# A change to a kernel

A Trainium2 kernel in raw Bass. Each change is traced through the code before it is run; then its result is given, and at the end why.

## The inputs

From the reference program:

~~~python
kernel_name = 'mk_decoder_postln_d1_seqx_r4_b80d73'
~~~

The reference program's inputs, by name, type and shape:

~~~text
x: float32 [2, 1024, 256]
ctx_1024: float32 [2, 64, 256]
mask_BxS2_ik0: int32 [2, 64]
L0_attn_qkv_w: float32 [768, 256]
L0_attn_qkv_b: float32 [768]
L0_attn_out_w: float32 [256, 256]
L0_attn_out_b: float32 [256]
L0_xattn_Wq: float32 [256, 256]
L0_xattn_Wk: float32 [256, 256]
L0_xattn_Wv: float32 [256, 256]
L0_xattn_Wo: float32 [256, 256]
L0_ffn_router_w: float32 [256, 16]
L0_ffn_router_b: float32 [16]
L0_ffn_w1: float32 [16, 256, 512]
L0_ffn_b1: float32 [16, 512]
L0_ffn_w2: float32 [16, 512, 256]
L0_ffn_b2: float32 [16, 256]
~~~

## The kernel

This version passes the check below. Parts that the changes do not touch are left out, as marked.

~~~python
from contextlib import ExitStack
import concourse.bass as bass
from concourse import mybir
from concourse.alu_op_type import AluOpType as ALU
F32 = mybir.dt.float32
F32R = mybir.dt.float32r
I32 = mybir.dt.int32
U32 = mybir.dt.uint32
ACT = mybir.ActivationFunctionType
AX = mybir.AxisListType
ds = bass.ds
P = 128
B, S, D = 2, 1024, 256
KD = D // P
NT = B * S // P
TPB = S // P
HEADS, DK, SK = 16, 16, 64
HPC = P // DK
PAIRS = HEADS // 2
VW = DK + 1
LG = PAIRS * 2 * VW
E, K, I = 16, 4, 512
KI = I // P
CAP = B * S
SLOT = 256
RW = D + 16
NOWHERE = B * S * K
NSTEP = (B * S * K) // SLOT + E - 1
SUM_BANKS = 5
# ... lines 30 to 38 stand in the diff
def freed(t):
    return t + 1
def upto(t, ahead):
    return min(t + ahead, NT - 1) if isinstance(t, int) else t + ahead
def pipeline(eng, n, stages):
    depth = max(skew for skew, _ in stages)
    first = depth + depth % 2 + 2
    pairs = (n - first) // 2
    def static(t):
        for skew, fn in stages:
            if 0 <= t - skew < n:
                fn(t - skew, (t - skew) % 2, (t - skew) // 2)
    for t in range(first):
        static(t)
    if pairs > 0:
        with eng.Fori(first // 2, first // 2 + pairs) as i:
            for q in range(2):
                for skew, fn in stages:
                    par = (q - skew) % 2
                    half = (q - skew - par) // 2
                    fn(i * 2 + (q - skew), par, i + half)
    for t in range(first + 2 * max(pairs, 0), n + depth):
        static(t)
def decoder_layer(nc, x, ctx, mask, qkv_w, qkv_b, out_w, out_b, wq, wk, wv, wo,
# ... lines 63 to 65 left out
    x_rows = x.rearrange("b s d -> (b s) d")
# ... lines 67 to 69 left out
    with ExitStack() as stack:
        names = []
        def sem(name):
            return stack.enter_context(nc.semaphore(name))
        def count(name):
            s = sem(name)
# ... lines 76 to 79 left out
        ps = stack.enter_context(nc.psum_tensor("ps", [P, 8, 512], F32))
        ident = sb("ident", [P, P])
        ones = sb("ones", [P, P])
# ... lines 83 to 87 left out
        x_all = sb("x_all", [P, NT, D])
# ... lines 89 to 96 left out
        xs = sb("xs", [P, 2, D])
# ... lines 98 to 104 left out
        def sbe(name, shape, dt=F32):
            return sb(name, shape, dt, early)
        a_h, a_l = sbe("a_h", [P, KD, D], F32R), sbe("a_l", [P, KD, D], F32R)
        wvo_h, wvo_l = sbe("wvo_h", [P, KD, D], F32R), sbe("wvo_l", [P, KD, D], F32R)
        zeros = sbe("zeros", [P, 1, RW])
        home_i = sbe("home_i", [P, 2, K], I32)
        blk = sbe("blk", [P, HPC])
        mask_i = sbe("mask_i", [P, B, SK], I32)
        keep = sbe("keep", [P, B, SK])
        hide = sbe("hide", [1, B, SK])
        hide_r = sbe("hide_r", [1, B, HPC, SK], F32R)
        one_r = sbe("one_r", [1, P], F32R)
        rb = sbe("rb", [P, E])
        rw = sbe("rw", [P, KD, E])
        bq = sbe("bq", [P, KD])
        bv = sbe("bv", [P, KD])
        bo = sbe("bo", [P, D])
        u = sbe("u", [P, KD])
# ... lines 123 to 133 stand in the diff
        cq = sbe("cq", [P, 2, KD, P])
        cpT = sbe("cpT", [P, PAIRS, P])
        nmax = sbe("nmax", [P, 2])
        nmaxs = sbe("nmaxs", [P, 2])
        rsum = sbe("rsum", [P, 2])
        rinv = sbe("rinv", [P, 2])
# ... lines 140 to 163 left out
        def sbs(name, shape, dt=F32):
            return sb(name, shape, dt, setup)
        n_qkv = sbs("n_qkv", [P, 3 * KD, D])
        n_out = sbs("n_out", [P, KD, D])
        n_x = sbs("n_x", [P, 4, KD, D])
        n_ctx = sbs("n_ctx", [P, D])
        aoT = sbs("aoT", [P, KD, D])
        wkT = sbs("wkT", [P, KD, D])
        wvT = sbs("wvT", [P, KD, D])
# ... lines 173 to 179 stand in the diff
        late = ExitStack()
        def sbl(name, shape, dt=F32):
            return sb(name, shape, dt, late)
        ends = sbl("ends", [P, E])
        ntile = sbl("ntile", [P, E])
        cnt = sbl("cnt", [P, E])
# ... lines 186 to 206 left out
        gat = sbl("gat", [P, NT, K, D])
        acc = sbl("acc", [P, 2, K, D])
        ot = sbl("ot", [P, 2, D])
        shT = sbl("shT", [E, NT, P])
        wy = sbl("wy", [P, 2, D])
# ... lines 212 to 222 stand in the diff
        mx = count("mx"); mxs = count("mxs"); ex = count("ex"); tp = count("tp"); pth = count("pth"); ptl = count("ptl")
        o_ps = count("o_ps"); ri = count("ri"); res = count("res"); bns = count("bns"); bna = count("bna")
        var = count("var"); rst = count("rst"); x1 = count("x1"); x1k = count("x1k")
        t1 = count("t1"); x1c = count("x1c")
        cq_ps = count("cq_ps"); cqc = count("cqc"); cs_ps = count("cs_ps"); first_ok = sem("first_ok"); causal_ok = sem("causal_ok")
# ... lines 228 to 236 left out
        sc_dma = [[sem(f"sc_dma{p}{r}") for r in range(K)] for p in range(2)]
        tb = sem("tb"); tb_ps = sem("tb_ps"); tb_dve = sem("tb_dve")
        f_x = [sem("f_x0"), sem("f_x1")]; f_w1 = [sem("f_w10"), sem("f_w11")]
        f_w2 = [sem("f_w20"), sem("f_w21")]; f_b1 = [sem("f_b10"), sem("f_b11")]; lsh = count("lsh")
# ... lines 241 to 243 left out
        st_y = [[sem(f"st_y{p}{c}") for c in range(2)] for p in range(2)]
        hm = count("hm"); hmon = count("hmon"); hmrow = count("hmrow")
        wyk = count("wyk"); wsm = count("wsm"); sh_pe = sem("sh_pe"); sh_act = sem("sh_act"); eb = sem("eb"); xb = sem("xb"); shift_ok = count("shift_ok")
        g_dma = [sem("g_dma0"), sem("g_dma1")]
        ac = [count(f"ac{r}") for r in range(K)]
        ebns = count("ebns"); ebna = count("ebna"); evar = count("evar"); erst = count("erst"); eo = count("eo")
        st_o = [sem("st_o0"), sem("st_o1")]
        def mm3(pe, o, ah, al, bh, bl, first, last):
            pe.matmul(o, ah, bh, start=first, stop=False)
            pe.matmul(o, ah, bl, start=False, stop=False)
            return pe.matmul(o, al, bh, start=False, stop=last)
        f = lambda ap: ap.bitcast(F32)
# ... lines 256 to 273 stand in the diff
                             zeros[:].broadcast_to([P, 8, RW])).then_inc(ld_zero, 16)
            sp.dma_start(xg_dram[E * CAP:E * CAP + SLOT, :].rearrange("(p c) d -> p c d", p=P),
                         zeros[:].broadcast_to([P, SLOT // P, RW])).then_inc(ld_zero, 16)
            sp.wait_ge(tb, 1)
            for p in range(2):
                for r in range(K):
                    sp.wait_ge(sc_dma[p][r], 16 * (NT // 2))
            def load_step(t, p, k):
                rx = sp.value_load(tab[0:1, ds(t, 1)], min_val=0, max_val=E * CAP)
                re = sp.value_load(tab[1:2, ds(t, 1)], min_val=0, max_val=E - 1)
                sp.wait_ge(gt, freed(t))
                sp.wait_ge(hm, freed(t))
                sp.dma_start(xg[:, p], xg_dram[ds(rx, SLOT), :].rearrange("(c p) d -> p c d", p=P)).then_inc(f_x[p], 16)
                sp.wait_ge(w1h, freed(t))
                sp.wait_ge(w1l, freed(t))
                sp.dma_start(w1f[:, p], w1_rows[ds(re * D, D), :].rearrange("(k p) h -> p k h", p=P)).then_inc(f_w1[p], 16)
                sp.wait_ge(w2h, freed(t))
                sp.wait_ge(w2l, freed(t))
                sp.dma_start(w2f[:, p], w2_rows[ds(re * I, I), :].rearrange("(p j) d -> p j d", j=KI)).then_inc(f_w2[p], 16)
                sp.wait_ge(gel, freed(t))
                sp.sem_inc(passed, 1)
                sp.dma_start(b1f[:, p], b1[ds(re, 1), :].rearrange("o (p j) -> (o p) j", j=KI)).then_inc(f_b1[p], 16)
            pipeline(sp, NSTEP, [(0, load_step)])
            for p in range(2):
                for c in range(2):
                    sp.wait_ge(st_y[p][c], 16 * ((NSTEP + 1 - p) // 2))
            def load_results(t, p, k):
                if not (isinstance(t, int) and t < 2):
                    sp.wait_ge(g_dma[p], 16 * k)
                sp.dma_start(gat[:, ds(t, 1)].rearrange("p a r d -> p (a r d)"),
                             yg_dram[ds(t * P * K, P * K), :].rearrange("(p r) d -> p (r d)", r=K)).then_inc(g_dma[p], 16)
            pipeline(sp, NT, [(0, load_results)])
            for p in range(2):
# ... lines 307 to 313 stand in the diff
            pool.memset(mhalf[:], -0.5).then_inc(c_pool, 1)
            pool.memset(trie[:], 1.0).then_inc(c_pool, 1)
            pool.iota(iota16i[:], [[1, E]], base=0, channel_multiplier=0).then_inc(c_pool, 1)
            pool.iota(thr_i[:], [[SLOT, CAP // SLOT]], base=0, channel_multiplier=0).then_inc(c_pool, 1)
# ... lines 318 to 343 stand in the diff
            def keep_x1(t, p, k):
                pool.wait_ge(x1, done(t))
                pool.tensor_copy(x_all[:, ds(t, 1), :], xs[:, ds(p, 1), :]).then_inc(x1k, 1)
            pipeline(pool, NT, [(0, root), (0, keep_x1)])
            def causal(t, p, k):
                if isinstance(t, int) and t < B:
                    pool.wait_ge(first_ok, t + 1)
                    pool.affine_select(prob[:, p].rearrange("p (h k) -> p h k", k=SK), prob[:, p].rearrange("p (h k) -> p h k", k=SK),
                                       [[0, HEADS], [-1, SK]], ALU.is_ge, HIDDEN, base=0, channel_multiplier=1).then_inc(causal_ok, 1)
# ... lines 353 to 355 left out
            def dispatch(t, p, k):
# ... lines 357 to 359 left out
                pool.sem_inc(passed, 1)
# ... lines 361 to 364 left out
            pool.wait_ge(ld_zero, 16 * (E * CAP // (8 * P) + 1))
            pipeline(pool, NT, [(1, causal), (3, root2), (6, dispatch)])
            def split_w2(t, p, k):
                pool.wait_ge(w2h, done(t))
                pool.wait_ge(yps, freed(t))
                pool.tensor_tensor(w2_l[:, p], w2f[:, p], f(w2_h[:, p]), ALU.subtract).then_inc(w2l, 1)
            def results(t, p, k):
                pool.wait_ge(yok, done(t))
                pool.wait_ge(hmrow, done(t))
                pool.sem_inc(passed, 1)
# ... lines 375 to 378 left out
            pipeline(pool, NSTEP, [(3, results), (0, split_w2)])
# ... lines 380 to 382 left out
            def first_term(t, p, k):
                pool.wait_ge(wyk, done(t))
                pool.wait_ge(ac[1], freed(t))
                pool.tensor_tensor(wsum_x[:, ds(p, 1)], wy[:, ds(p, 1)], x_all[:, ds(t, 1), :], ALU.add).then_inc(wsm, 1)
            pool.wait_ge(xb, NT // 2)
            pipeline(pool, NT, [(3, root3), (0, first_term)])
        @block.tensor
        def _(pe):
            def turn(bank, w):
                for kc in range(KD):
                    for ko in range(KD):
# ... lines 394 to 408 stand in the diff
                                   n_qkv[:, KD + ko], start=ko == 0, stop=ko == KD - 1)
            mm.then_inc(c_mm, 1)
            pe.wait_ge(c_dve, 1)
            for kc in range(KD):
                for ko in range(KD):
# ... lines 414 to 420 stand in the diff
            for kc in range(KD):
                for ko in range(KD):
# ... lines 423 to 429 stand in the diff
                                   start=ki == 0, stop=ki == KD - 1)
            mm.then_inc(c_mm, 1)
            for b in range(B):
                for ki in range(KD):
                    mm = pe.matmul(ps[:, 2, b * D:(b + 1) * D], cT2[:, ki, b].rearrange("p a k -> p (a k)"),
                                   wvT[:, ki], start=ki == 0, stop=ki == KD - 1)
# ... lines 436 to 459 stand in the diff
                pe.wait_ge(ql, freed(k) + 1)
                for jc in range(KD):
                    for ic in range(KD):
                        mm = mm3(pe, ps[:, 6, jc * 2 * P:(jc + 1) * 2 * P],
                                 a_h[:, ic, jc * P:(jc + 1) * P], a_l[:, ic, jc * P:(jc + 1) * P],
                                 xT_h[:, ic, ds(t * P, 2 * P)], xT_l[:, ic, ds(t * P, 2 * P)], ic == 0, ic == KD - 1)
                mm.then_inc(q_ps, 1)
            def scores(t, p, k):
# ... lines 468 to 471 left out
                for jc in range(KD):
                    for kh in range(2):
                        mm = mm3(pe, ps[:, 2 * p + kh, :], q_h[:, jc, p], q_l[:, jc, p],
                                 xT_h[:, jc, ds(b * S + kh * 512, 512)], xT_l[:, jc, ds(b * S + kh * 512, 512)],
                                 jc == 0, jc == KD - 1)
                mm.then_inc(s_ps, 1)
            def turn_p(t, p, k):
                pe.wait_ge(ex, done(t))
                pe.wait_ge(ptl, freed(t) + 1)
                for kt in range(TPB):
                    mm = pe.transpose(ps[:, 4 + kt // 4, (kt % 4) * P:(kt % 4 + 1) * P],
                                      prob[:, p, kt * P:(kt + 1) * P], ident[:])
                mm.then_inc(tp, 1)
            def attend(t, p, k):
# ... lines 486 to 489 left out
                for kt in range(TPB):
                    mm = mm3(pe, ps[:, 7, 0:D], pT_h[:, kt], pT_l[:, kt],
                             v_h[:, ds(b * TPB + kt, 1), :].rearrange("p a d -> p (a d)"),
                             v_l[:, ds(b * TPB + kt, 1), :].rearrange("p a d -> p (a d)"), kt == 0, kt == TPB - 1)
                mm.then_inc(o_ps, 1)
            def turn_x1(t, p, k):
                pe.wait_ge(x1, done(t))
                for kc in range(KD):
                    mm = pe.transpose(ps[:, 7, D + kc * P:D + (kc + 1) * P], xs[:, p, kc * P:(kc + 1) * P], ident[:])
# ... lines 499 to 505 stand in the diff
                    for ic in range(KD):
                        mm = pe.matmul(ps[:, 4, oc * P:(oc + 1) * P], wqT[:, ic, oc * P:(oc + 1) * P],
                                       x1T[:, ic, ds(p * S + k * P, P)], start=ic == 0, stop=ic == KD - 1)
                mm.then_inc(cq_ps, 1)
            def cscores(t, p, k):
                pe.wait_ge(cqc, done(t))
                pe.wait_ge(csub, freed(t) + 1)
                for hc in range(KD):
                    pe.matmul(ps[:, hc], cq[:, p, hc], kb[:, p * KD + hc].rearrange("p h k -> p (h k)"), start=True, stop=False)
                    mm = pe.matmul(ps[:, hc], one_r[:], hide_r[:, p].rearrange("p h k -> p (h k)"), start=False, stop=True)
                mm.then_inc(cs_ps, 1)
            def cturn_p(t, p, k):
                pe.wait_ge(cex, done(t))
                pe.wait_ge(cpc, freed(t) + 1)
                for g in range(PAIRS):
                    mm = pe.transpose(ps[:, 2 + g // 4, (g % 4) * P:(g % 4 + 1) * P],
                                      prob[:, p, g * P:(g + 1) * P], ident[:])
                mm.then_inc(ctp, 1)
            def cattend(t, p, k):
# ... lines 525 to 528 left out
                for g in range(PAIRS):
                    mm = pe.matmul(ps[:, 5, g * 2 * VW:(g + 1) * 2 * VW], cpT[:, g], vb[:, p, g], start=True, stop=True)
# ... lines 531 to 560 left out
            def positions(t, p, k):
# ... lines 562 to 565 left out
                pe.matmul(ps[:, 7, D + E:D + 2 * E], ones[:], mk[:, p], start=True, stop=True).then_inc(pos_ps, 1)
# ... lines 567 to 574 left out
            pe.wait_ge(ld_b2, 16)
# ... lines 576 to 582 left out
            for m in range(NT // 2):
                pe.wait_ge(sh_act, m // 2 + 1)
                if m == 2:
                    pe.wait_ge(tb_dve, TABLE_STEPS)
                    pe.transpose(ps[0:2, 7, 0:NSTEP], tabf[:], ident[0:NSTEP, 0:NSTEP]).then_inc(tb_ps, 1)
# ... lines 588 to 602 left out
            def up(t, p, k):
# ... lines 604 to 607 left out
                for j in range(KI):
                    for kc in range(KD):
                        mm = mm3(pe, ps[:, 2 + 2 * p + j // 2, (j % 2) * SLOT:(j % 2 + 1) * SLOT],
                                 w1_h[:, p, kc, j::KI], w1_l[:, p, kc, j::KI], gT_h[:, p, kc], gT_l[:, p, kc],
                                 kc == 0, kc == KD - 1)
                mm.then_inc(hps, 1)
            def down(t, p, k):
# ... lines 615 to 618 left out
                for c in range(2):
                    for j in range(KI):
                        mm = mm3(pe, ps[:, 6 + p, c * D:(c + 1) * D], h_h[:, p, j, c * P:(c + 1) * P],
                                 h_l[:, p, j, c * P:(c + 1) * P], w2_h[:, p, j], w2_l[:, p, j], j == 0, j == KI - 1)
                mm.then_inc(yps, 1)
            pipeline(pe, NSTEP, [(0, turn_g), (1, up), (2, down)])
        @block.scalar
        def _(act):
            for kc in range(KD):
                for dst, base in ((bq, 0), (bv, 2 * D)):
                    act.dma_start(dst[:, kc:kc + 1], qkv_b[base + kc * P:base + (kc + 1) * P].rearrange("(p o) -> p o", o=1)).then_inc(ld_c, 16)
            act.dma_start(bo[:], out_b.rearrange("(o d) -> o d", o=1).broadcast_to([P, D])).then_inc(ld_c, 16)
            act.dma_start(mask_i[:].rearrange("p b k -> p (b k)"),
                          mask.rearrange("b k -> (b k)").rearrange("(o n) -> o n", o=1).broadcast_to([P, B * SK])).then_inc(ld_c, 16)
            act.dma_start(rb[:], router_b.rearrange("(o e) -> o e", o=1).broadcast_to([P, E])).then_inc(ld_c, 16)
# ... lines 634 to 656 stand in the diff
                act.wait_ge(q_ps, done(k))
                act.wait_ge(s_ps, freed(t) + 1)
                for jc in range(KD):
                    ins = act.activation(q_h[:, jc].rearrange("p a c -> p (a c)"), ps[:, 6, jc * 2 * P:(jc + 1) * 2 * P], ACT.Identity,
                                         bias=u[:, jc:jc + 1])
                ins.then_inc(qh, 1)
            def p_high(t, p, k):
                act.wait_ge(tp, done(t))
                act.wait_ge(o_ps, freed(t) + 1)
                act.activation(pT_h[:].rearrange("p k c -> p (k c)"), ps[:, 4:6].rearrange("p b c -> p (b c)"),
                               ACT.Copy).then_inc(pth, 1)
# ... lines 668 to 674 left out
            def x1_turned(t, p, k):
                act.wait_ge(t1, done(t))
                act.activation(x1T[:, :, ds(t * P, P)], ps[:, 7, D:2 * D].rearrange("p (k c) -> p k c", c=P),
                               ACT.Copy).then_inc(x1c, 1)
            pipeline(act, NT, [(2, p_high), (3, x1_turned), (0, q_high), (1, exps)])
            def q_out(t, p, k):
                act.wait_ge(cq_ps, done(t))
                act.wait_ge(cs_ps, freed(t))
                act.activation(cq[:, p].rearrange("p k c -> p (k c)"), ps[:, 4, 0:D], ACT.Copy).then_inc(cqc, 1)
            def p_out(t, p, k):
                act.wait_ge(ctp, done(t))
                act.wait_ge(co_ps, freed(t) + 1)
                act.activation(cpT[:].rearrange("p k c -> p (k c)"), ps[:, 2:4].rearrange("p b c -> p (b c)"),
                               ACT.Copy).then_inc(cpc, 1)
            def o_out(t, p, k):
                act.wait_ge(cot, done(t))
                act.wait_ge(cy, freed(t) + 1)
                act.activation(oT[:].rearrange("p k c -> p (k c)"), ps[:, 6, 0:D], ACT.Copy).then_inc(coc, 1)
# ... lines 693 to 695 left out
            def x2_turned(t, p, k):
                act.wait_ge(t2, done(t))
                act.wait_ge(lg_ps, freed(t))
                act.activation(x2T[:, p].rearrange("p k c -> p (k c)"), ps[:, 6, D:2 * D], ACT.Copy).then_inc(x2t, 1)
            def keep_x2(t, p, k):
                act.wait_ge(x2, done(t))
                act.activation(x_all[:, ds(p * TPB + k, 1), :], xs[:, ds(p, 1), :], ACT.Copy).then_inc(x2k, 1)
            def pack(t, p, k):
# ... lines 704 to 707 left out
                act.sem_inc(passed, 1)
                act.activation(xd[:, p, :, 0:D], x_all[:, ds(p * TPB + k, 1), :].broadcast_to([P, K, D]), ACT.Copy).then_inc(xdc, 1)
# ... lines 710 to 713 left out
            for g in range(NT // 4):
                act.wait_ge(sh_pe, g + 1)
                act.activation(shT[:, 4 * g:4 * g + 4].rearrange("e t c -> e (t c)"), ps[0:E, g % 2], ACT.Copy).then_inc(sh_act, 1)
            def y_out(t, p, k):
# ... lines 718 to 721 left out
                act.activation(yb[:, p].rearrange("p c d -> p (c d)"), ps[:, 6 + p], ACT.Copy).then_inc(yok, 1)
            def g_high(t, p, k):
                act.wait_ge(gt, done(t))
                act.wait_ge(hps, freed(t))
                act.activation(gT_h[:, p].rearrange("p k c -> p (k c)"), ps[:, p], ACT.Copy).then_inc(gth, 1)
            def gelus(t, p, k):
# ... lines 728 to 731 left out
                for j in range(KI):
                    ins = act.activation(hf[:, p, j], ps[:, 2 + 2 * p + j // 2, (j % 2) * SLOT:(j % 2 + 1) * SLOT],
                                         ACT.Gelu, bias=b1f[:, p, j:j + 1])
                ins.then_inc(gel, 1)
            def h_high(t, p, k):
                act.wait_ge(gel, done(t))
                act.wait_ge(yps, freed(t))
                act.activation(h_h[:, p], hf[:, p], ACT.Copy).then_inc(hh, 1)
            pipeline(act, NSTEP, [(3, y_out), (0, g_high), (1, gelus), (1, h_high)])
            def weighted(t, p, k):
                act.wait_ge(g_dma[p], 16 * k + 16)
                act.wait_ge(wsm, freed(t))
                act.activation(wy[:, p], gat[:, ds(t, 1), 0].rearrange("p a d -> p (a d)"), ACT.Copy,
                               scale=wts_all[:, ds(t, 1), 0:1].rearrange("p a r -> p (a r)")).then_inc(wyk, 1)
# ... lines 746 to 750 left out
            def store_out(t, p, k):
                act.wait_ge(eo, done(t))
                act.dma_start(out_rows[ds(t * P, P), :], ot[:, p]).then_inc(st_o[p], 16)
            pipeline(act, NT, [(0, weighted), (3, out_norm), (3, store_out)])
        @block.vector
        def _(dve):
            n = [0]
            def step(ins):
                n[0] += 1
                ins.then_inc(c_dve, 1)
            def low(o, src, hi):
                step(dve.tensor_tensor(o, src, f(hi), ALU.subtract))
# ... lines 763 to 768 stand in the diff
            dve.wait_ge(c_pe, 6)
# ... lines 770 to 791 stand in the diff
            assert n[0] == VO_OK, n[0]
# ... lines 793 to 824 stand in the diff
                dve.wait_ge(s_bn, done(t))
                dve.sem_inc(passed, 1)
                dve.bn_aggr(mv[:, p], bn[:, p]).then_inc(s_ag, 1)
                dve.wait_ge(s_ag, done(t))
# ... lines 829 to 835 stand in the diff
                dve.tensor_reduce(nmax[:, p:p + 1], ps[:, 2 * p:2 * p + 2].rearrange("p b c -> p (b c)"), AX.X, ALU.max).then_inc(mx, 1)
                dve.wait_ge(mx, done(t))
                dve.tensor_scalar(nmaxs[:, p:p + 1], nmax[:, p:p + 1], -1.0 / 16.0, None, ALU.mult).then_inc(mxs, 1)
            def q_low(t, p, k):
                if p:
                    return
                dve.wait_ge(qh, done(k))
                dve.wait_ge(s_ps, freed(t) + 1)
                for jc in range(KD):
                    ins = dve.scalar_tensor_tensor(q_l[:, jc].rearrange("p a c -> p (a c)"), ps[:, 6, jc * 2 * P:(jc + 1) * 2 * P], u[:, jc:jc + 1],
                                                   f(q_h[:, jc].rearrange("p a c -> p (a c)")), ALU.add, ALU.subtract)
                ins.then_inc(ql, 1)
            def p_low(t, p, k):
                dve.wait_ge(pth, done(t))
                dve.wait_ge(o_ps, freed(t) + 1)
                dve.tensor_tensor(pT_l[:].rearrange(flat), ps[:, 4:6].rearrange("p b c -> p (b c)"), f(pT_h[:].rearrange(flat)),
                                  ALU.subtract).then_inc(ptl, 1)
            def finish(t, p, k):
# ... lines 854 to 857 left out
                dve.scalar_tensor_tensor(yres[:, p], ps[:, 7, 0:D], rinv[:, p:p + 1],
                                         x_all[:, ds(t, 1), :].rearrange("p a d -> p (a d)"), ALU.mult, ALU.add).then_inc(res, 1)
                dve.wait_ge(t1, freed(t))
                dve.wait_ge(x1k, freed(t))
                norm(t, p, yres[:, p], xs[:, p], res, bns, bna, var, rst, x1)
# ... lines 863 to 874 left out
            def sub_max(t, p, k):
                dve.wait_ge(cmx, done(t))
                dve.wait_ge(ctp, freed(t))
                dve.tensor_tensor(prob[:, p].rearrange(heads, k=SK), scored(t, p),
                                  hmax[:, p].unsqueeze(2).broadcast_to([P, HEADS, SK]), ALU.subtract).then_inc(csub, 1)
            pv = ps[:, 5, 0:PAIRS * 2 * VW].rearrange("p (h c) -> p h c", c=VW)
            def head_inv(t, p, k):
                dve.wait_ge(co_ps, done(t))
                dve.reciprocal(hinv[:, p].unsqueeze(2), pv[:, :, DK:VW]).then_inc(cinv, 1)
            def head_norm(t, p, k):
                dve.wait_ge(cinv, done(t))
                dve.wait_ge(cot, freed(t))
                dve.tensor_tensor(octx[:, p].rearrange("p (h d) -> p h d", d=DK), pv[:, :, 0:DK],
                                  hinv[:, p].unsqueeze(2).broadcast_to([P, HEADS, DK]), ALU.mult).then_inc(co, 1)
            def residual2(t, p, k):
                dve.wait_ge(cy, done(t))
                dve.tensor_tensor(yres[:, p], ps[:, 7, 0:D],
                                  x_all[:, ds(p * TPB + k, 1), :].rearrange("p a d -> p (a d)"), ALU.add).then_inc(cres, 1)
# ... lines 893 to 895 left out
            def aggr2(t, p, k):
                dve.wait_ge(cbns, done(t))
                dve.sem_inc(passed, 1)
                dve.bn_aggr(mv[:, p], bn[:, p]).then_inc(cbna, 1)
            def var2(t, p, k):
                dve.wait_ge(cbna, done(t))
                dve.tensor_scalar(ve[:, p:p + 1], mv[:, p, 1:2], EPS, None, ALU.add).then_inc(cvar, 1)
            def norm2(t, p, k):
# ... lines 904 to 906 left out
                dve.tensor_scalar(xs[:, p], yres[:, p], mv[:, p, 0:1], rstd[:, p:p + 1], ALU.subtract, ALU.mult).then_inc(x2, 1)
            def logits_out(t, p, k):
                dve.wait_ge(lg_ps, done(t))
                dve.wait_ge(co_ps, done(upto(t, 2)))
                dve.tensor_tensor(lg[:, p], ps[:, 5, LG:LG + E], rb[:], ALU.add).then_inc(lgb, 1)
# ... lines 912 to 917 left out
            def router_probs(t, p, k):
                dve.wait_ge(lin, done(t))
                dve.tensor_scalar(rp[:, p], lexp[:, p], linv[:, p:p + 1], None, ALU.mult).then_inc(lpr, 1)
            def largest(t, p, k):
                dve.wait_ge(lpr, done(t))
                dve.sem_inc(passed, 1)
                dve.max(mx8[:, p], rp[:, p]).then_inc(l8, 1)
            def chosen(t, p, k):
                dve.wait_ge(l8, done(t))
                dve.sem_inc(passed, 1)
                dve.max_index(ix8[:, p], mx8[:, p], rp[:, p]).then_inc(li8, 1)
                dve.tensor_reduce(wsum[:, p:p + 1], mx8[:, p, 0:K], AX.X, ALU.add).then_inc(lws, 1)
# ... lines 930 to 934 left out
                dve.tensor_tensor(oh[:, p], iota16[:].unsqueeze(1).broadcast_to([P, K, E]),
                                  ixf[:, p].unsqueeze(2).broadcast_to([P, K, E]), ALU.is_equal).then_inc(loh, 1)
                dve.wait_ge(lwi, done(t))
                dve.tensor_scalar(wts_all[:, ds(p * TPB + k, 1), :].rearrange("p a r -> p (a r)"), mx8[:, p, 0:K], winv[:, p:p + 1],
                                  None, ALU.mult).then_inc(lw, 1)
                dve.wait_ge(loh, done(t))
                dve.wait_ge(pos_ps, freed(t))
                dve.tensor_reduce(mk[:, p], oh[:, p].rearrange("p r e -> p e r"), AX.X, ALU.add).then_inc(lmk, 1)
            def all_shares(t, p, k):
                dve.wait_ge(lmk, done(t))
                dve.scalar_tensor_tensor(shares[:, ds(p * TPB + k, 1), :].rearrange("p a e -> p (a e)"), rp[:, p], winv[:, p:p + 1],
                                         mk[:, p], ALU.mult, ALU.mult).then_inc(lsh, 1)
            def rows_of(t, p, k):
# ... lines 948 to 950 left out
                dve.tensor_tensor(pos[:, p], ps[:, 7, D:D + E], carry[:], ALU.add).then_inc(lpos, 1)
            def next_rows(t, p, k):
                dve.wait_ge(pos_ps, done(t))
                dve.tensor_tensor(carry[:], ps[:, 7, D + E:D + 2 * E], carry[:], ALU.add).then_inc(lcar, 1)
            def pick_rows(t, p, k):
                dve.wait_ge(lpos, done(t))
                dve.tensor_tensor(ohp[:, p], oh[:, p], pos[:, p].unsqueeze(1).broadcast_to([P, K, E]), ALU.mult).then_inc(lohp, 1)
            def slots(t, p, k):
                dve.wait_ge(lohp, done(t))
                dve.tensor_reduce(slotf[:, p], ohp[:, p], AX.X, ALU.add).then_inc(lsl, 1)
            def indices(t, p, k):
# ... lines 962 to 966 left out
                dve.tensor_scalar(xd[:, p, :, D], xd[:, p, :, D], -float(P * K), None, ALU.add).then_inc(dest, 1)
# ... lines 968 to 971 left out
            def tstep(ins):
                m[0] += 1
                ins.then_inc(tb_dve, 1)
# ... lines 975 to 997 left out
            for m in range(NT // 2):
                dve.wait_ge(eb, m + 1)
                pair = x_all[:, 2 * m:2 * m + 2].rearrange("p a d -> p (a d)")
                dve.tensor_tensor(pair, ps[:, 2 + m % SUM_BANKS], pair, ALU.add).then_inc(xb, 1)
            def split_w1(t, p, k):
# ... lines 1003 to 1006 left out
                dve.tensor_tensor(w1_l[:, p], w1f[:, p], f(w1_h[:, p]), ALU.subtract).then_inc(w1l, 1)
# ... lines 1008 to 1019 left out
            def g_low(t, p, k):
                dve.wait_ge(gth, done(t))
                dve.wait_ge(hps, freed(t))
                dve.tensor_tensor(gT_l[:, p].rearrange(flat), ps[:, p], f(gT_h[:, p].rearrange(flat)), ALU.subtract).then_inc(gtl, 1)
            def h_low(t, p, k):
                dve.wait_ge(hh, done(t))
                dve.wait_ge(yps, freed(t))
                dve.tensor_tensor(h_l[:, p], hf[:, p], f(h_h[:, p]), ALU.subtract).then_inc(hl, 1)
            def home_rows(t, p, k):
# ... lines 1029 to 1032 left out
                dve.tensor_scalar(home_row[:, p], home_on[:, p], -1.0, float(NOWHERE), ALU.mult, ALU.add).then_inc(hmrow, 1)
            pipeline(dve, NSTEP, [(1, w2_high), (3, home_rows), (2, home_further), (0, home_in), (0, g_low), (0, split_w1), (1, h_low)])
            def term(r):
                def add(t, p, k):
# ... lines 1037 to 1045 left out
                    dve.scalar_tensor_tensor(acc[:, p, r], gat[:, ds(t, 1), r].rearrange("p a d -> p (a d)"),
                                             wts_all[:, ds(t, 1), r:r + 1].rearrange("p a r -> p (a r)"),
                                             prev, ALU.mult, ALU.add).then_inc(ac[r], 1)
# ... lines 1049 to 1052 left out
            def aggr3(t, p, k):
                dve.wait_ge(ebns, done(t))
                dve.sem_inc(passed, 1)
                dve.bn_aggr(mv[:, p], bn[:, p]).then_inc(ebna, 1)
            def var3(t, p, k):
                dve.wait_ge(ebna, done(t))
                dve.tensor_scalar(ve[:, p:p + 1], mv[:, p, 1:2], EPS, None, ALU.add).then_inc(evar, 1)
            def shift3(t, p, k):
                dve.wait_ge(erst, done(t))
                dve.scalar_tensor_tensor(shift[:, p:p + 1], mv[:, p, 0:1], -1.0, rstd[:, p:p + 1], ALU.mult, ALU.mult).then_inc(shift_ok, 1)
# ... lines 1063 to 1080 left out
~~~

## The check

Each version is built for the chip and then run in the instruction-level simulator with its race detector on. The run must end, and the outputs must be finite and agree with the reference within bounds. A version can fail by a data race, a semaphore race, a deadlock, NaN or inf, wrong values, a read of memory that it has not written, or a refusal by the build. The simulator fills memory that was never written with NaN and refuses most reads of bytes that still belong to an earlier tile. The race detector takes semaphore waits and drains, with what follows from them, as order. Queue order serves between TensorE's matmuls and transposes, except in the row-tile case below; on another engine it does not order a compute instruction's write after an earlier compute instruction's read, whatever the distance. It also counts as data races, when nothing orders them, two engines on one PSUM bank and 32-partition quadrant, reads included; two matmuls from different row tiles of one tiling mode into one bank and quadrant; and two Pool instructions in which different Q7 cores both read or both write the same 16 partitions, the cores being counted from each operand's start partition. A wait on an engine's compute instruction covers its earlier compute instructions. Most reads of SBUF or PSUM bytes last written under another tensor's name are refused, padding included.

## Change 1, to the kernel above

~~~diff
--- before.py
+++ after.py
@@ -30,9 +30,9 @@
 EPS = 1e-5
 NEG = -10000.0
 HIDDEN = NEG * 4.0
-POOL_SETUP = 21
+POOL_SETUP = 19
 TABLE_STEPS = 14
-VO_OK, SETUP_DVE = 18, 29
+KEEP_OK, VO_OK, SETUP_DVE = 2, 13, 15
 BIAS = 2
 def done(t):
     return t + 1 + BIAS
@@ -123,11 +123,14 @@
         vo = sbe("vo", [P, D])
         wqT = sbe("wqT", [P, KD, D])
         woT = sbe("woT", [P, KD, D])
+        x_in = sbe("x_in", [P, 2, 2, D])
+        kt = sbe("kt", [P, KD, P])
+        v_sb = sbe("v_sb", [P, B, D])
         kb = sbe("kb", [P, B * KD, HPC, SK])
         vb = sbe("vb", [P, B, PAIRS, 2 * VW])
         xT_h, xT_l = sbe("xT_h", [P, KD, B * S], F32R), sbe("xT_l", [P, KD, B * S], F32R)
         v_h, v_l = sbe("v_h", [P, NT, D], F32R), sbe("v_l", [P, NT, D], F32R)
-        sT_h, sT_l = sbe("sT_h", [P, 2, KD, P], F32R), sbe("sT_l", [P, 2, KD, P], F32R)
+        sT_h, sT_l = sbe("sT_h", [P, 2, KD, 2, P], F32R), sbe("sT_l", [P, 2, KD, 2, P], F32R)
         q_h, q_l = sbe("q_h", [P, KD, 2, P], F32R), sbe("q_l", [P, KD, 2, P], F32R)
         prob = sbe("prob", [P, 2, S])
         pT_h, pT_l = sbe("pT_h", [P, TPB, P], F32R), sbe("pT_l", [P, TPB, P], F32R)
@@ -173,7 +176,6 @@
         cT = sbs("cT", [P, KD, P])
         cT2 = sbs("cT2", [P, KD, B, 2, SK])
         bvr = sbs("bvr", [P, KD, P])
-        kt = sbs("kt", [P, KD, P])
         setup.close()
         x1T = sbe("x1T", [P, KD, B * S])
         early.close()
@@ -212,11 +214,11 @@
         wsum_x = sbl("wsum_x", [P, 2, D])
         shift = sbl("shift", [P, 2])
         late.close()
-        ld_w = sem("ld_w"); ld_wx = sem("ld_wx"); ld_c = sem("ld_c"); ld_zero = sem("ld_zero"); ld_b2 = sem("ld_b2")
+        ld_out = sem("ld_out"); ld_qkv = sem("ld_qkv"); ld_wx = sem("ld_wx"); ld_c = sem("ld_c"); ld_zero = sem("ld_zero"); ld_b2 = sem("ld_b2")
         ld_x = [sem("ld_x0"), sem("ld_x1")]
         c_pool = sem("c_pool"); c_dve = sem("c_dve"); c_pe = sem("c_pe"); c_act = sem("c_act")
         passed = sem("passed")
-        c_mm = sem("c_mm"); z_ok = sem("z_ok")
+        c_mm = sem("c_mm"); ident_0 = sem("ident_0"); ident_ok = sem("ident_ok"); mask_ok = sem("mask_ok"); kv_ok = sem("kv_ok"); z_ok = sem("z_ok")
         xT_ps = count("xT_ps"); sTh = count("sTh"); sTl = count("sTl"); v_ps = count("v_ps")
         vh = count("vh"); vl = count("vl"); xres = count("xres"); xTh = count("xTh"); xTl = count("xTl")
         q_ps = count("q_ps"); qh = count("qh"); ql = count("ql"); s_ps = count("s_ps")
@@ -256,18 +258,18 @@
         block = stack.enter_context(nc.Block())
         @block.sync
         def _(sp):
-            for s in names:
-                sp.sem_inc(s, BIAS)
-            sp.dma_start(n_qkv[:], qkv_w.rearrange("(k p) c -> p k c", p=P)).then_inc(ld_w, 16)
-            sp.dma_start(n_out[:], out_w.rearrange("(k p) c -> p k c", p=P)).then_inc(ld_w, 16)
+            sp.dma_start(n_out[:], out_w.rearrange("(k p) c -> p k c", p=P)).then_inc(ld_out, 16)
+            sp.dma_start(n_qkv[:], qkv_w.rearrange("(k p) c -> p k c", p=P)).then_inc(ld_qkv, 16)
             for n, w in enumerate((wq, wk, wv, wo)):
                 sp.dma_start(n_x[:, n], w.rearrange("(k p) c -> p k c", p=P)).then_inc(ld_wx, 16)
             sp.dma_start(n_ctx[:], ctx.rearrange("b s d -> (b s) d")).then_inc(ld_wx, 16)
+            for s in names:
+                sp.sem_inc(s, BIAS)
             def load_x(t, p, k):
                 sp.wait_ge(xT_ps, freed(t))
                 sp.wait_ge(xres, freed(t))
-                sp.dma_start(xs[:, p], x_rows[ds(t * P, P), :]).then_inc(ld_x[p], 16)
-            pipeline(sp, NT, [(0, load_x)])
+                sp.dma_start(x_in[:, p], x_rows[ds(t * 2 * P, 2 * P), :].rearrange("(a p) d -> p a d", p=P)).then_inc(ld_x[p], 16)
+            pipeline(sp, NT // 2, [(0, load_x)])
             sp.wait_ge(z_ok, 1)
             with sp.Fori(0, E * CAP // (8 * P)) as i:
                 sp.dma_start(xg_dram[ds(i * (8 * P), 8 * P), :].rearrange("(p c) d -> p c d", c=8),
@@ -307,7 +309,9 @@
                 sp.wait_ge(st_o[p], 16 * (NT // 2))
         @block.gpsimd
         def _(pool):
-            pool.memset(ident[:], 0.0).then_inc(c_pool, 1)
+            pool.memset(ident[:], 0.0).then_inc(ident_0, 1)
+            pool.wait_ge(ident_0, 1)
+            pool.affine_select(ident[:], ident[:], [[-1, P]], ALU.not_equal, 1.0, base=0, channel_multiplier=1).then_inc(ident_ok, 1)
             pool.memset(ones[:], 1.0).then_inc(c_pool, 1)
             pool.memset(tri[:], 1.0).then_inc(c_pool, 1)
             pool.memset(blk[:], 1.0).then_inc(c_pool, 1)
@@ -318,26 +322,47 @@
             pool.iota(sid_i[:], [[1, 1]], base=0, channel_multiplier=1).then_inc(c_pool, 1)
             pool.memset(xd[:], 0.0).then_inc(c_pool, 1)
             pool.iota(home_i[:], [[-TPB * P * K, 2], [-1, K]], base=NOWHERE + P * K, channel_multiplier=-K).then_inc(c_pool, 1)
-            pool.wait_ge(c_pool, 11)
-            pool.affine_select(ident[:], ident[:], [[-1, P]], ALU.not_equal, 1.0, base=0, channel_multiplier=1).then_inc(c_pool, 1)
+            pool.wait_ge(c_pool, 10)
             pool.affine_select(tri[:], tri[:], [[1, P]], ALU.is_gt, 0.0, base=0, channel_multiplier=-1).then_inc(c_pool, 1)
             pool.affine_select(blk[:], blk[:], [[-DK, HPC]], ALU.is_ge, 0.0, base=0, channel_multiplier=1).then_inc(c_pool, 1)
             pool.affine_select(trie[:], trie[:], [[1, E], [-1, E]], ALU.is_ge, 0.0, base=0, channel_multiplier=0).then_inc(c_pool, 1)
-            pool.wait_ge(c_pool, 15)
+            pool.wait_ge(c_pool, 13)
             pool.affine_select(blk[:], blk[:], [[DK, HPC]], ALU.is_ge, 0.0, base=DK - 1, channel_multiplier=-1).then_inc(c_pool, 1)
             pool.tensor_copy(iota16[:], iota16i[:]).then_inc(c_pool, 1)
             pool.tensor_copy(thr[:], thr_i[:]).then_inc(c_pool, 1)
             pool.tensor_copy(sid[:], sid_i[:]).then_inc(c_pool, 1)
             pool.tensor_copy(xd[:, :, :, D], home_i[:]).then_inc(c_pool, 1)
-            pool.wait_ge(c_pool, 20)
+            pool.wait_ge(c_pool, 18)
             pool.tensor_scalar(carry[:], iota16[:], float(CAP), 0.0, ALU.mult, ALU.add).then_inc(c_pool, 1)
             pool.memset(zeros[:], 0.0).then_inc(z_ok, 1)
+            pool.memset(vb[:], 0.0).then_inc(mask_ok, 1)
+            pool.wait_ge(c_dve, KEEP_OK)
+            pool.tensor_scalar(hide[:], keep[0:1], -1.0, -HIDDEN, ALU.add, ALU.mult).then_inc(mask_ok, 1)
+            pool.tensor_copy(one_r[:], ones[0:1]).then_inc(mask_ok, 1)
+            pool.wait_ge(mask_ok, 3)
+            for b in range(B):
+                pool.tensor_copy(hide_r[:, b], hide[:, b].unsqueeze(1).broadcast_to([1, HPC, SK])).then_inc(mask_ok, 1)
             def residual(t, p, k):
                 if isinstance(t, int) and t == 0:
                     pool.wait_ge(c_dve, VO_OK)
                 pool.wait_ge(ld_x[p], 16 * k + 16)
-                pool.tensor_tensor(x_all[:, ds(t, 1), :], xs[:, ds(p, 1), :], vo[:].unsqueeze(1), ALU.add).then_inc(xres, 1)
-            pipeline(pool, NT, [(0, residual)])
+                pool.tensor_tensor(x_all[:, ds(t * 2, 2), :], x_in[:, p], vo[:].unsqueeze(1).broadcast_to([P, 2, D]), ALU.add).then_inc(xres, 1)
+            pipeline(pool, NT // 2, [(0, residual)])
+            pool.wait_ge(c_dve, SETUP_DVE)
+            kv = 0
+            def kv_step(ins, kv):
+                ins.then_inc(kv_ok, 1)
+                pool.wait_ge(kv_ok, kv + 1)
+                return kv + 1
+            for b in range(B):
+                for hc in range(KD):
+                    kv = kv_step(pool.tensor_tensor(kb[:, b * KD + hc], kt[:, hc, b * SK:(b + 1) * SK].unsqueeze(1).broadcast_to([P, HPC, SK]),
+                                                    blk[:].unsqueeze(2).broadcast_to([P, HPC, SK]), ALU.mult), kv)
+                for a in range(2):
+                    rows = slice(a * SK, (a + 1) * SK)
+                    kv = kv_step(pool.tensor_copy(vb[rows, b, :, a * VW:a * VW + DK],
+                                                  v_sb[rows, b].rearrange("p (g h d) -> p g h d", h=2, d=DK)[:, :, a]), kv)
+                    kv = kv_step(pool.memset(vb[rows, b, :, a * VW + DK:(a + 1) * VW], 1.0), kv)
             def root(t, p, k):
                 pool.wait_ge(var, done(t))
                 pool.tensor_tensor(rstd[:, p:p + 1], ve[:, p:p + 1], mhalf[:], ALU.pow).then_inc(rst, 1)
@@ -394,15 +419,10 @@
                         mm = pe.transpose(ps[:, bank, kc * D + ko * P:kc * D + (ko + 1) * P],
                                           w[:, ko, kc * P:(kc + 1) * P], ident[:])
                 mm.then_inc(c_pe, 1)
-            pe.wait_ge(c_pool, POOL_SETUP)
-            pe.wait_ge(ld_w, 32)
+            pe.wait_ge(ident_ok, 1)
+            pe.wait_ge(ld_out, 16)
             turn(0, n_out)
-            pe.wait_ge(ld_wx, 80)
-            for n in range(4):
-                turn(1 + n, n_x[:, n])
-            for kc in range(KD):
-                mm = pe.transpose(ps[:, 5, kc * P:(kc + 1) * P], n_ctx[:, kc * P:(kc + 1) * P], ident[:])
-            mm.then_inc(c_pe, 1)
+            pe.wait_ge(ld_qkv, 16)
             for kc in range(KD):
                 for ko in range(KD):
                     mm = pe.matmul(ps[:, 6, kc * D:(kc + 1) * D], n_qkv[:, ko, kc * P:(kc + 1) * P],
@@ -414,7 +434,13 @@
                     mm = pe.matmul(ps[:, 7, kc * D:(kc + 1) * D], n_qkv[:, 2 * KD + ko, kc * P:(kc + 1) * P],
                                    aoT[:, ko], start=ko == 0, stop=ko == KD - 1)
             mm.then_inc(c_mm, 1)
-            pe.wait_ge(c_dve, 8)
+            pe.wait_ge(ld_wx, 80)
+            for n in range(4):
+                turn(1 + n, n_x[:, n])
+            for kc in range(KD):
+                mm = pe.transpose(ps[:, 5, kc * P:(kc + 1) * P], n_ctx[:, kc * P:(kc + 1) * P], ident[:])
+            mm.then_inc(c_pe, 1)
+            pe.wait_ge(c_dve, 11)
             pe.wait_ge(ld_c, 16 * 9)
             for ko in range(KD):
                 pe.matmul(ps[:, 0, 0:D], bvr[:, ko], aoT[:, ko], start=ko == 0, stop=ko == KD - 1)
@@ -423,7 +449,7 @@
                     mm = pe.matmul(ps[:, 0, D + kc:D + kc + 1], n_qkv[:, KD + ko, kc * P:(kc + 1) * P],
                                    bq[:, ko:ko + 1], start=ko == 0, stop=ko == KD - 1)
             mm.then_inc(c_mm, 1)
-            pe.wait_ge(c_dve, 9)
+            pe.wait_ge(c_act, 3)
             for ko in range(KD):
                 for ki in range(KD):
                     mm = pe.matmul(ps[:, 1, ko * P:(ko + 1) * P], wkT[:, ki, ko * P:(ko + 1) * P], cT[:, ki],
@@ -436,24 +462,27 @@
             mm.then_inc(c_mm, 1)
             pe.wait_ge(c_dve, SETUP_DVE)
             pe.wait_ge(c_act, 4)
+            pe.wait_ge(c_pool, POOL_SETUP)
             def turn_x(t, p, k):
                 pe.wait_ge(ld_x[p], 16 * k + 16)
                 pe.wait_ge(sTl, freed(t))
                 for kc in range(KD):
-                    mm = pe.transpose(ps[:, p, kc * P:(kc + 1) * P], xs[:, p, kc * P:(kc + 1) * P], ident[:])
+                    for a in range(2):
+                        mm = pe.transpose(ps[:, p, (kc * 2 + a) * P:(kc * 2 + a + 1) * P], x_in[:, p, a, kc * P:(kc + 1) * P], ident[:])
                 mm.then_inc(xT_ps, 1)
             def values(t, p, k):
                 pe.wait_ge(sTl, done(t))
                 pe.wait_ge(sTh, done(t))
                 pe.wait_ge(vl, freed(t))
-                for kc in range(KD):
-                    mm = mm3(pe, ps[:, 2 + p, 0:D], sT_h[:, p, kc], sT_l[:, p, kc], wvo_h[:, kc], wvo_l[:, kc],
-                             kc == 0, kc == KD - 1)
+                for a in range(2):
+                    for kc in range(KD):
+                        mm = mm3(pe, ps[:, 2 + p, a * D:(a + 1) * D], sT_h[:, p, kc, a], sT_l[:, p, kc, a],
+                                 wvo_h[:, kc], wvo_l[:, kc], kc == 0, kc == KD - 1)
                 mm.then_inc(v_ps, 1)
-            pipeline(pe, NT, [(0, turn_x), (1, values)])
-            pe.wait_ge(vl, done(NT - 1))
-            pe.wait_ge(vh, done(NT - 1))
-            pe.wait_ge(xTl, done(NT - 1))
+            pipeline(pe, NT // 2, [(0, turn_x), (1, values)])
+            pe.wait_ge(vl, done(NT // 2 - 1))
+            pe.wait_ge(vh, done(NT // 2 - 1))
+            pe.wait_ge(xTl, done(NT // 2 - 1))
             def query(t, p, k):
                 if p:
                     return
@@ -499,7 +528,8 @@
                 mm.then_inc(t1, 1)
             pipeline(pe, NT, [(2, turn_p), (1, scores), (3, turn_x1), (0, query), (2, attend)])
             pe.wait_ge(x1c, done(NT - 1))
-            pe.wait_ge(c_dve, SETUP_DVE)
+            pe.wait_ge(kv_ok, B * (KD + 4))
+            pe.wait_ge(mask_ok, 3 + B)
             def cquery(t, p, k):
                 pe.wait_ge(cqc, freed(t) + 1)
                 for oc in range(KD):
@@ -634,23 +664,23 @@
             for kc in range(KD):
                 act.dma_start(rw[:, kc], router_w[kc * P:(kc + 1) * P, :]).then_inc(ld_c, 16)
             act.dma_start(b2s[:], b2).then_inc(ld_b2, 16)
+            act.wait_ge(c_mm, 1)
+            act.activation(a_h[:].rearrange("p k c -> p (k c)"), ps[:, 6], ACT.Copy).then_inc(c_act, 1)
+            act.wait_ge(c_mm, 2)
+            act.activation(wvo_h[:].rearrange("p k c -> p (k c)"), ps[:, 7], ACT.Copy).then_inc(c_act, 1)
             act.wait_ge(c_pe, 2)
             act.activation(wqT[:].rearrange("p k c -> p (k c)"), ps[:, 1], ACT.Copy).then_inc(c_act, 1)
             act.wait_ge(c_pe, 5)
             act.activation(woT[:].rearrange("p k c -> p (k c)"), ps[:, 4], ACT.Copy).then_inc(c_act, 1)
-            act.wait_ge(c_mm, 1)
-            act.activation(a_h[:].rearrange("p k c -> p (k c)"), ps[:, 6], ACT.Copy).then_inc(c_act, 1)
-            act.wait_ge(c_mm, 2)
-            act.activation(wvo_h[:].rearrange("p k c -> p (k c)"), ps[:, 7], ACT.Copy).then_inc(c_act, 1)
             def x_high(t, p, k):
                 act.wait_ge(xT_ps, done(t))
                 act.wait_ge(v_ps, freed(t))
-                act.activation(sT_h[:, p].rearrange("p k c -> p (k c)"), ps[:, p, 0:D], ACT.Copy).then_inc(sTh, 1)
-                act.activation(xT_h[:, :, ds(t * P, P)], ps[:, p, 0:D].rearrange("p (k c) -> p k c", c=P), ACT.Copy).then_inc(xTh, 1)
+                act.activation(sT_h[:, p].rearrange("p k a c -> p (k a c)"), ps[:, p], ACT.Copy).then_inc(sTh, 1)
+                act.activation(xT_h[:, :, ds(t * 2 * P, 2 * P)], ps[:, p].rearrange("p (k c) -> p k c", k=KD), ACT.Copy).then_inc(xTh, 1)
             def v_high(t, p, k):
                 act.wait_ge(v_ps, done(t))
-                act.activation(v_h[:, ds(t, 1), :].rearrange("p a d -> p (a d)"), ps[:, 2 + p, 0:D], ACT.Copy).then_inc(vh, 1)
-            pipeline(act, NT, [(0, x_high), (1, v_high)])
+                act.activation(v_h[:, ds(t * 2, 2), :].rearrange("p a d -> p (a d)"), ps[:, 2 + p], ACT.Copy).then_inc(vh, 1)
+            pipeline(act, NT // 2, [(0, x_high), (1, v_high)])
             def q_high(t, p, k):
                 if p:
                     return
@@ -763,6 +793,13 @@
             flat = "p k c -> p (k c)"
             dve.wait_ge(c_pe, 1)
             step(dve.tensor_copy(aoT[:].rearrange(flat), ps[:, 0]))
+            dve.wait_ge(ld_c, 16 * 9)
+            step(dve.tensor_scalar(keep[:], mask_i[:], 0.0, None, ALU.not_equal))
+            assert n[0] == KEEP_OK, n[0]
+            dve.wait_ge(c_act, 1)
+            low(a_l[:].rearrange(flat), ps[:, 6], a_h[:].rearrange(flat))
+            dve.wait_ge(c_act, 2)
+            low(wvo_l[:].rearrange(flat), ps[:, 7], wvo_h[:].rearrange(flat))
             dve.wait_ge(c_pe, 4)
             step(dve.tensor_copy(wkT[:].rearrange(flat), ps[:, 2]))
             step(dve.tensor_copy(wvT[:].rearrange(flat), ps[:, 3]))
@@ -770,22 +807,8 @@
             step(dve.tensor_copy(cT[:].rearrange(flat), ps[:, 5, 0:D]))
             for a in range(2):
                 step(dve.tensor_copy(cT2[:, :, :, a], ps[:, 5, 0:D].rearrange("p (k b s) -> p k b s", b=B, s=SK)))
-            dve.wait_ge(ld_c, 16 * 9)
             for kc in range(KD):
                 step(dve.tensor_copy(bvr[:, kc], bv[:, kc:kc + 1].broadcast_to([P, P])))
-            dve.wait_ge(c_act, 3)
-            low(a_l[:].rearrange(flat), ps[:, 6], a_h[:].rearrange(flat))
-            dve.wait_ge(c_act, 4)
-            low(wvo_l[:].rearrange(flat), ps[:, 7], wvo_h[:].rearrange(flat))
-            step(dve.tensor_scalar(keep[:], mask_i[:], 0.0, None, ALU.not_equal))
-            dve.wait_ge(c_pool, POOL_SETUP)
-            step(dve.tensor_copy(one_r[:], ones[0:1]))
-            step(dve.memset(vb[:], 0.0))
-            dve.wait_ge(c_dve, n[0])
-            step(dve.tensor_scalar(hide[:], keep[0:1], -1.0, -HIDDEN, ALU.add, ALU.mult))
-            dve.wait_ge(c_dve, n[0])
-            for b in range(B):
-                step(dve.tensor_copy(hide_r[:, b], hide[:, b].unsqueeze(1).broadcast_to([1, HPC, SK])))
             dve.wait_ge(c_mm, 3)
             step(dve.tensor_copy(u[:], ps[:, 0, D:D + KD]))
             step(dve.tensor_tensor(vo[:], ps[:, 0, 0:D], bo[:], ALU.add))
@@ -793,32 +816,22 @@
             dve.wait_ge(c_mm, 4)
             step(dve.tensor_tensor(kt[:].rearrange("p k (b s) -> p k b s", s=SK), ps[:, 1, 0:D].rearrange("p (k b s) -> p k b s", b=B, s=SK),
                                    keep[:].unsqueeze(1).broadcast_to([P, KD, B, SK]), ALU.mult))
-            dve.wait_ge(c_dve, n[0])
-            for b in range(B):
-                for hc in range(KD):
-                    step(dve.tensor_tensor(kb[:, b * KD + hc], kt[:, hc, b * SK:(b + 1) * SK].unsqueeze(1).broadcast_to([P, HPC, SK]),
-                                           blk[:].unsqueeze(2).broadcast_to([P, HPC, SK]), ALU.mult))
             dve.wait_ge(c_mm, 5)
-            for b in range(B):
-                for a in range(2):
-                    rows = slice(a * SK, (a + 1) * SK)
-                    src = ps[rows, 2, b * D:(b + 1) * D].rearrange("p (g h d) -> p g h d", h=2, d=DK)[:, :, a]
-                    step(dve.tensor_copy(vb[rows, b, :, a * VW:a * VW + DK], src))
-            for a in range(2):
-                rows = slice(a * SK, (a + 1) * SK)
-                step(dve.memset(vb[rows, :, :, a * VW + DK:(a + 1) * VW], 1.0))
+            step(dve.tensor_copy(v_sb[:].rearrange("p b d -> p (b d)"), ps[:, 2]))
             assert n[0] == SETUP_DVE, n[0]
+            dve.wait_ge(c_pool, POOL_SETUP)
             def x_low(t, p, k):
                 dve.wait_ge(xTh, done(t))
                 dve.wait_ge(v_ps, freed(t))
-                dve.tensor_tensor(sT_l[:, p].rearrange(flat), ps[:, p, 0:D], f(sT_h[:, p].rearrange(flat)), ALU.subtract).then_inc(sTl, 1)
+                dve.tensor_tensor(sT_l[:, p].rearrange("p k a c -> p (k a c)"), ps[:, p], f(sT_h[:, p].rearrange("p k a c -> p (k a c)")),
+                                  ALU.subtract).then_inc(sTl, 1)
                 dve.wait_ge(sTl, done(t))
-                dve.tensor_copy(xT_l[:, :, ds(t * P, P)], f(sT_l[:, p])).then_inc(xTl, 1)
+                dve.tensor_copy(xT_l[:, :, ds(t * 2 * P, 2 * P)], f(sT_l[:, p].rearrange("p k a c -> p k (a c)"))).then_inc(xTl, 1)
             def v_low(t, p, k):
                 dve.wait_ge(vh, done(t))
-                dve.tensor_tensor(v_l[:, ds(t, 1), :].rearrange("p a d -> p (a d)"), ps[:, 2 + p, 0:D],
-                                  f(v_h[:, ds(t, 1), :].rearrange("p a d -> p (a d)")), ALU.subtract).then_inc(vl, 1)
-            pipeline(dve, NT, [(0, x_low), (1, v_low)])
+                dve.tensor_tensor(v_l[:, ds(t * 2, 2), :].rearrange("p a d -> p (a d)"), ps[:, 2 + p],
+                                  f(v_h[:, ds(t * 2, 2), :].rearrange("p a d -> p (a d)")), ALU.subtract).then_inc(vl, 1)
+            pipeline(dve, NT // 2, [(0, x_low), (1, v_low)])
             def norm(t, p, src, dst, s_in, s_bn, s_ag, s_var, s_rst, s_out):
                 dve.wait_ge(s_in, done(t))
                 dve.bn_stats(bn[:, p], src).then_inc(s_bn, 1)
@@ -829,7 +842,7 @@
                 dve.tensor_scalar(ve[:, p:p + 1], mv[:, p, 1:2], EPS, None, ALU.add).then_inc(s_var, 1)
                 dve.wait_ge(s_rst, done(t))
                 dve.tensor_scalar(dst, src, mv[:, p, 0:1], rstd[:, p:p + 1], ALU.subtract, ALU.mult).then_inc(s_out, 1)
-            dve.wait_ge(xres, done(NT - 1))
+            dve.wait_ge(xres, done(NT // 2 - 1))
             def row_max(t, p, k):
                 dve.wait_ge(s_ps, done(t))
                 dve.wait_ge(ex, freed(t))
~~~

### Trace

1. Hunks in order.
- Constants: `POOL_SETUP` 19, `KEEP_OK, VO_OK, SETUP_DVE = 2, 13, 15`.
- New early buffers `x_in` [P,2,2,D], `v_sb`, and `kt` (moved out of `setup`); `sT_h/sT_l` doubled.
- `ld_w` split into `ld_out`, `ld_qkv`; new `ident_0`, `ident_ok`, `mask_ok`, `kv_ok`.
- SP: BIAS increments follow the weight DMAs; `load_x` loads two tiles, 8 trips.
- Pool: `ident` first; takes over `vb`, `hide`, `one_r`, `hide_r`, `kb`; `residual` on pairs.
- PE: bank 6 and 7 matmuls precede the turns into banks 1 to 5; waits `c_dve` 11, `c_act` 3; `turn_x`, `values` fill whole banks 0 to 3; the cross phase waits on `kv_ok`, `mask_ok`.
- ACT: setup order `a_h`, `wvo_h`, `wqT`, `woT`; `x_high`, `v_high` on pairs.
- DVE: setup reordered, `v_sb` copy, `x_low`, `v_low` on pairs.

2. Counts. `c_pool`: `ones`, `tri`, `blk`, `mhalf`, `trie`, four iotas and `xd` make 10 (ones 1, tri 2, blk 3, mhalf 4, trie 5, iota16i 6, thr_i 7, sid_i 8, xd 9, home_i 10). Three selects give 13, five more give 18, `carry` 19. All match. `c_dve`: `aoT` 1, `keep` 2, `a_l` 3, `wvo_l` 4, `wkT` 5, `wvT` 6, `cT` 7, `cT2` 8 and 9, `bvr` 10 and 11, `u` 12, `vo` 13, `kt` 14, `v_sb` 15. All three asserts hold. `kv_ok`: per batch 2 + 2·2 = 6, total 12 = `B * (KD + 4)`. `mask_ok`: 3 + 2 = 5.

3. Setup banks. `c_mm` 1 is bank 6, 2 is bank 7, 3 bank 0, 4 bank 1, 5 bank 2. `c_pe`: 1 is `n_out`, 2 to 5 the four weights, 6 the context.
- Is bank 6 read by ACT and DVE together? `low(a_l...)` follows `dve.wait_ge(c_act, 1)`, which is now `a_h`; bank 7 likewise with `c_act` 2 = `wvo_h`. Ordered.
- Bank 0 rewrite: `c_dve` 11 covers the `aoT` read (1) and `bvr`.
- Bank 1 rewrite by the `wkT` matmuls: `pe.wait_ge(c_act, 3)` is now the `wqT` copy out of bank 1; `wkT` and `cT` lie under 11.
- Bank 2 rewrite: its reader `wkT` is step 5, `cT2` and `wvT` are at most 9.
- `turn_x` and `values` reuse banks 0 to 3 after `c_dve` 15 and `c_act` 4.

4. Can setup hang? PE needs `c_dve` 1 before bank 7, which needs only `c_pe` 1. DVE step 2 needs `ld_c` 144, issued at ACT's top with no wait. ACT needs `c_mm` 1, 2, then `c_pe` 2, 5; PE yields these before it waits for 11. Pool reaches `c_pool` 19 before `wait_ge(c_dve, KEEP_OK)`, so `dve.wait_ge(c_pool, POOL_SETUP)` is met. No cycle.

5. Late BIAS. Could a `freed` wait be met by a real increment instead of the bias? Take `sTl`: `freed(0)` = 1. The first real `sTl` needs `xT_ps`, which needs `ld_x`, and SP issues that DMA after the `sem_inc` loop. Every counted semaphore in the printed code descends from `ld_x`; setup uses plain `sem` names only. The bias therefore precedes all real increments.

6. Aliasing. `x_in`, `kt`, `v_sb` are allocated before `setup` opens, so they share no bytes with the setup buffers; `x1T` overlays the setup space but not `kt`, which Pool now reads late. Space growth per partition: `x_in` 4096, `v_sb` 2048, `kt` 1024, `sT` 2 × 2048 = 4096, about 11 KiB. Lines 83 to 87, 89 to 96, 98 to 104 and 140 to 163 are left out, so no total can be formed.

7. Pair pipeline, n = 8. Stage skew 0: `first` 2, three loop pairs, t 2 to 7. Skews 0 and 1: `first` 4, two pairs, static tail t = 8. `load_x(t)` waits `xT_ps`, `xres` ≥ t+1, that is t−1 real increments: trips 0 to t−2 done, so slot p is free. At t = 7: value 8, six real, trip 5 (slot 1) done. `ld_x[p]` waits 16k+16, one DMA in flight per slot. Bank p: `turn_x(t)` waits `sTl` of t−2, which follows `xTh` of t−2. `x_low` reads it only after `xTh` `done(t)`. `values(t)` waits `vl` of t−2, which follows `vh`. `sT_l` slot rewrite against the `xT_l` copy of t−2: `dve.wait_ge(sTl, done(t-1))` covers that earlier DVE instruction. End waits are `done(7)` = 10 = 2 + 8.

8. Layout. The bank holds columns (kc, a, c) = 4 × 128 = 512. `sT_h` "(k a c)" matches; `xT_h` takes k = kc, 256 tokens (a c), and `x_in` row a·128+p of pair t is token t·256 + a·128 + p. `values` writes tile a at `a * D`, matching `v_h[:, ds(t*2, 2), :]`. Two accumulation groups share bank 2+p: the Trainium skill's "PSUM — Partial Sum Buffer" warns that a start clears the bank's written bits. Group a = 0 ends before a = 1 starts, and data are kept. Values stand.

9. New Pool operands. All are SBUF; the PSUM read went to DVE's `v_sb` copy. `hide` reads `keep` after `c_dve` 2. `one_r` reads `ones`, covered by `c_pool` waits. `hide_r` follows `mask_ok` 3; its two copies write different b on partition 0, one core. `kb` reads `kt` and `blk` after `c_dve` 15 and `c_pool` 18. `one_r` and `hide_r` are F32R outputs written by Pool; the Trainium skill does not say whether the builder accepts this, so it stays open.

10. Pool core rule. The Trainium skill's "GPSIMD Engine Reference" warns that consecutive Pool instructions are no barrier between Q7 cores. Neighbours:
- `hide`, `one_r`, `hide_r` start at partition 0: core 0 in each, the same core as the full-tile `vb` memset there.
- `rows` 64 to 127 are counted from their own start, so core 0 serves partition 64 while a full-tile instruction uses core 4. Each `kv_step` waits on `kv_ok` after itself, so no two overlap, and `root` follows the last wait.
- The first `kv_step` (`kb`, all 128 partitions) is not ordered after `residual(7)`, but both start at 0 with equal core mapping and touch different tensors. Its wait then covers all earlier Pool work, before any half-tile instruction at 64.
- `memset(vb)` precedes the `vb` copies through `mask_ok` 3.

11. Removed waits. DVE's early `c_pool` wait guarded `ones` and `blk`, now read on Pool; it returns before `x_low`. PE's moved to before `turn_x`; setup PE work shows only `ident`, under `ident_ok`. `xs` is now first written by `norm`, read after `x1`. `x_all` is read by `finish` after `xres` `done(7)`. `cscores` and `cattend` read `kb`, `vb`, `hide_r`, `one_r` after `kv_ok` 12 and `mask_ok` 5. The `kv` block needs only `c_dve` 15, so `root` is delayed, not blocked.

12. Weighing. No fault follows from the printed lines. Left open are the SBUF total and the F32R writes on Pool, both of which would show as a build refusal. The riskiest new access is the Pool copy into `vb[rows, ...]` at partitions 64 to 127, closed by `pool.wait_ge(kv_ok, kv + 1)` and `pool.wait_ge(mask_ok, 3)`. The version is expected to pass.

Verdict before the run: it passes the check (chance of passing: 72 in 100).

### Result

The version passed the check.

## Why change 1 passed

A near version failed with a data race:

~~~text
RaceCondition: Serialization hazard (Pool instruction with Q7 core 4 reading SBUF partitions 64-79 then Pool instruction with Q7 core 0 reading SBUF partitions 64-79): the earlier instruction is Pool instruction #42 and engine Pool is only synchronized with Pool instructions through #38 when the current instruction issues; two Q7 cores both reading, or both writing, the same 16 SBUF partitions at the same time can corrupt data and hang the Pool engine (seen on trn2 hardware). Make the Pool engine wait for the earlier instruction's completion before it issues the current one.
Earlier instruction:
[cut]
~~~

From that version to this one:

~~~diff
--- before.py
+++ after.py
@@ -350,13 +350,18 @@
             pipeline(pool, NT // 2, [(0, residual)])
             pool.wait_ge(c_dve, SETUP_DVE)
+            kv = 0
+            def kv_step(ins, kv):
+                ins.then_inc(kv_ok, 1)
+                pool.wait_ge(kv_ok, kv + 1)
+                return kv + 1
             for b in range(B):
                 for hc in range(KD):
-                    pool.tensor_tensor(kb[:, b * KD + hc], kt[:, hc, b * SK:(b + 1) * SK].unsqueeze(1).broadcast_to([P, HPC, SK]),
-                                       blk[:].unsqueeze(2).broadcast_to([P, HPC, SK]), ALU.mult).then_inc(kv_ok, 1)
+                    kv = kv_step(pool.tensor_tensor(kb[:, b * KD + hc], kt[:, hc, b * SK:(b + 1) * SK].unsqueeze(1).broadcast_to([P, HPC, SK]),
+                                                    blk[:].unsqueeze(2).broadcast_to([P, HPC, SK]), ALU.mult), kv)
                 for a in range(2):
                     rows = slice(a * SK, (a + 1) * SK)
-                    pool.tensor_copy(vb[rows, b, :, a * VW:a * VW + DK],
-                                     v_sb[rows, b].rearrange("p (g h d) -> p g h d", h=2, d=DK)[:, :, a]).then_inc(kv_ok, 1)
-                    pool.memset(vb[rows, b, :, a * VW + DK:(a + 1) * VW], 1.0).then_inc(kv_ok, 1)
+                    kv = kv_step(pool.tensor_copy(vb[rows, b, :, a * VW:a * VW + DK],
+                                                  v_sb[rows, b].rearrange("p (g h d) -> p g h d", h=2, d=DK)[:, :, a]), kv)
+                    kv = kv_step(pool.memset(vb[rows, b, :, a * VW + DK:(a + 1) * VW], 1.0), kv)
             def root(t, p, k):
                 pool.wait_ge(var, done(t))
~~~

The weak place is the `kv` block, which this change moves from DVE to Pool. It mixes instructions that start at partition 0 (`kb[:, b * KD + hc]` from `kt` and `blk`) with ones that start at 64 (`vb[rows, ...]` from `v_sb[rows, b]` at a = 1). Q7 cores are counted from the operand's start, so partitions 64-79 belong to core 4 in the first kind and to core 0 in the second.

The deciding rule comes from the message: two cores both reading, or both writing, the same 16 partitions at once can corrupt data and hang Pool. The printed message names only cores and partitions, so different tensors likely give no protection.

The near version only did `.then_inc(kv_ok, 1)`. The later instruction is likely the a = 1 `tensor_copy` for b = 0. The earlier, #42, is likely the second `kb` product: the last `ld_x` wait implies `xres` of trip 5, and four further instructions (trips 6 and 7, two `kb` products) fit #38 to #42.

The same instructions stand in the passing version. There `pool.wait_ge(kv_ok, kv + 1)` follows each of the 12 steps. Each copy at 64 therefore starts after all earlier Pool work; the b = 1 `kb` products start after the b = 0 steps at 64, and `root` after the last step. On the chip: not run.

The trace in hindsight. Step 10 decided it: core 0 against core 4 on partition 64, closed by the `kv_ok` wait after each step, which is the hazard the near version hit.

Two statements are false. Step 11 says "The `kv` block needs only `c_dve` 15"; it also stands behind `residual`'s `pool.wait_ge(ld_x[p], 16 * k + 16)`, up to 64 per slot. These are met, so no hang follows. Step 6 counts `kt` (1024 bytes) as growth, but `kt` only moved out of `setup`: the early buffers grow by 11264 bytes, while the net growth with `setup` open is 10240. The counts 19, 15, 12, 5 and `done(7)` = 10 recount correctly.

The pass settles both open doubts for the build: SBUF space and Pool's F32R writes. Step 5 rested on the left-out body of `count`, step 6 on left-out allocation lines.

To carry over. When work moves onto Pool and some operands start at a partition other than 0, count the Q7 cores from each operand's start. Check that a completion wait separates such an instruction from its Pool neighbours on both sides that cover the same partitions, reads included.
